# A change to a kernel

A Trainium2 kernel in raw Bass. Each change is traced through the code before it is run; then its result is given, and at the end why.

## The inputs

From the reference program:

~~~python
kernel_name = 'mk_decoder_postln_d2_seqx_r4_00c96a'
~~~

The reference program's inputs, by name, type and shape:

~~~text
x: float32 [16, 256, 256]
ctx_1024: float32 [16, 256, 256]
itok_BxSx64_0_2047: int32 [16, 256, 64]
L0_attn_W_in: float32 [256, 1024]
L0_attn_conv_w: float32 [512, 4]
L0_attn_conv_b: float32 [512]
L0_attn_W_xproj: float32 [512, 96]
L0_attn_W_dt: float32 [64, 512]
L0_attn_b_dt: float32 [512]
L0_attn_A_log: float32 [512, 16]
L0_attn_Dp: float32 [512]
L0_attn_W_out: float32 [512, 256]
L0_xattn_W_q: float32 [256, 256]
L0_xattn_W_kv_down: float32 [128, 256]
L0_xattn_W_kv_up: float32 [512, 128]
L0_xattn_W_out: float32 [256, 256]
L0_ffn_ln1_g: float32 [256]
L0_ffn_ln1_b: float32 [256]
L0_ffn_w1: float32 [1024, 256]
L0_ffn_b1: float32 [1024]
L0_ffn_ln2_g: float32 [1024]
L0_ffn_ln2_b: float32 [1024]
L0_ffn_w2: float32 [256, 1024]
L0_ffn_b2: float32 [256]
L1_attn_head_mask: float32 [16]
L1_attn_qkv_w: float32 [768, 256]
L1_attn_qkv_b: float32 [768]
L1_attn_fc_w: float32 [256, 256]
L1_attn_fc_b: float32 [256]
L1_xattn_Wq: float32 [256, 1024]
L1_xattn_Wkv: float32 [256, 2048]
L1_xattn_Wo: float32 [1024, 256]
L1_xattn_bo: float32 [256]
L1_ffn_router_w: float32 [256, 8]
L1_ffn_w_gate: float32 [8, 256, 128]
L1_ffn_w_up: float32 [8, 256, 128]
L1_ffn_w_down: float32 [8, 128, 256]
L1_ffn_ws_gate: float32 [256, 256]
L1_ffn_ws_up: float32 [256, 256]
L1_ffn_ws_down: float32 [256, 256]
~~~

## The kernel

This version passes the check below. Parts that the changes do not touch are left out, as marked.

~~~python
from contextlib import ExitStack
import numpy as np
import concourse.bass as bass
from concourse import mybir
F32 = mybir.dt.float32
BF16 = mybir.dt.bfloat16
I32 = mybir.dt.int32
ALU = mybir.AluOpType
ACT = mybir.ActivationFunctionType
AX = mybir.AxisListType.X
P = 128
B, T, D = 16, 256, 256
TT = T // P
KD = D // P
DI, NS, TAPS, RANK = 512, 16, 4, 64
M = DI // P
# ... lines 17 to 22 left out
FF = 1024
KF = FF // P
# ... lines 25 to 44 left out
def at(i, per, n):
    return i * per + n
def merged(first, second, order):
    ahead, turns = order
    pieces = {"x": first, "y": second}
    next(first), next(second)
    for _ in range(ahead):
        next(first)
# ... lines 53 to 59 left out
        self.eng, self.sem, self.i, self.per, self.n = eng, sem, i, per, 0
# ... lines 61 to 66 left out
        self.did(ins)
        self.settle()
    def close(self):
        assert self.n == self.per, f"steps per sequence: {self.n}, stated {self.per}"
X_STEPS = 55
END_STEPS = 5
DIGIT_STEPS = 8
DT_STEPS = 6
Y_STEPS = 38
A_STEPS = 5
AY_STEPS = 3
# ... lines 78 to 84 stand in the diff
    ("wout", (P, M, D), F32),
    ("wq0", (P, KD, 512), F32), ("wdown0", (P, KD, P), F32), ("wk0", (P, 512), F32),
    ("wv0", (P, D), F32), ("wo0", (P, KD, D), F32),
    ("ln1g", (P, D), F32), ("ln1b", (P, D), F32), ("fb2", (P, D), F32),
    ("wq1", (P, KD, 512), F32), ("wk1", (P, KD, 512), F32), ("wv1", (P, KD, D), F32),
    ("vb1", (P, D), F32), ("wo1", (P, KD, D), F32), ("ob1", (P, D), F32),
    ("ob2", (P, D), F32), ("selx", (P, 8, P), BF16), ("tri", (P, E, E), F32),
    ("router", (P, KD, E), F32),
]
FIRST = 21
def build(nc, dram, out):
    ctx = ExitStack()
    with ctx:
        def sb(name, shape, dt=F32):
            return ctx.enter_context(nc.sbuf_tensor(name, list(shape), dt))
        def sem(name):
            return ctx.enter_context(nc.semaphore(name))
        W = {name: sb(name, shape, dt) for name, shape, dt in RESIDENT}
        w1q = sb("w1q", (P, KD, FF), BF16)
        w2q = sb("w2q", (P, KF, D), BF16)
        wide = sb("wide", (P, 6144))
        down = sb("down", (P, KM * D))
        wq2, wk2, wv2 = (wide[:, 2048 * n:2048 * n + 2048].rearrange("p (k f) -> p k f", k=KD) for n in range(3))
        wgate, wup = (wide[:, 2560 * n:2560 * n + 2560].rearrange("p (k f) -> p k f", k=KD) for n in range(2))
        wo2 = down[:, 0:8 * D].rearrange("p (k d) -> p k d", d=D)
        wmoe = down[:].rearrange("p (k d) -> p k d", d=D)
        wscale = sb("wscale", (P, 8))
        epsc = sb("epsc", (P, 1))
        onec = sb("onec", (P, 1))
        aneg = sb("aneg", (P, UNITS, 2))
        xh = sb("xh", (P, 2, TT, D))
        xTx = sb("xTx", (P, KD, T))
        xTy = sb("xTy", (P, KD, T))
        ctxT = sb("ctxT", (P, 2, KD, T))
        idx = sb("idx", (P, P), I32)
        cntq = sb("cntq", (P, TT, T), BF16)
        cntk = sb("cntk", (P, TT, T), BF16)
        mask = sb("mask", (P, TT, T), BF16)
        VP0, VP1 = sb("VP0", (P, TT, VW)), sb("VP1", (P, TT, VW))
        nm0, nm1 = sb("nm0", (P, TT, P)), sb("nm1", (P, TT, P))
        shiftb = sb("shiftb", (P, TT, P), BF16)
        shiftT = sb("shiftT", (P, T), BF16)
        rmax = sb("rmax", (P, TT, 2, 8))
# ... lines 128 to 135 stand in the diff
        kbp, hmp, augp = sb("kbp", (P, 2, 4)), sb("hmp", (P, 2, 4)), sb("augp", (P, 2, 4))
        qbh = sb("qbh", (P, 4))
        hmq = sb("hmq", (P, 4))
        EARLY = 11792
        RX, RY = EARLY + 5632, 9216
        region_x = sb("region_x", (P, RX))
        region_y = sb("region_y", (P, RY))
        def carve(region, size, start, shape, dt=F32):
            n = int(np.prod(shape))
            words = n if dt != BF16 else n // 2
            assert start + words <= size, (start, shape)
# ... lines 147 to 158 left out
        xc, zs, conv = in_x(EARLY, (M, T)), in_x(EARLY + 1024, (M, T)), in_x(EARLY + 2048, (M, T))
        taps = [in_x(EARLY + 3072 + 512 * k, (2, T)) for k in range(TAPS - 1)]
        yT, csb = in_x(2048, (M, T)), in_x(EARLY + 5120, (2, T))
        bsb = in_x(1536, (2, T))
        dtr = in_x(4096, (T,))
        sp_x, sp_e, sp_l = conv, in_x(EARLY + 3072, (M, T)), in_x(EARLY + 4096, (M, T))
        sp_u = in_x(0, (M, T))
# ... lines 166 to 173 left out
        fh, qb, qT, hn = in_x(0, (TT, FF)), in_x(2048, (TT, FF), BF16), in_x(3072, (KF, T), BF16), in_x(4096, (TT, D))
# ... lines 175 to 182 left out
        scratch = nc.dram_tensor("rows_of_dt", (2, 2, P, M * T), F32)
        ps = ctx.enter_context(nc.psum_tensor("ps", [P, 8, 512], F32))
        def bank(n, a=None):
            ap = ps[:, n, :]
            return ap.rearrange("p (a b) -> p a b", a=a or 2)
# ... lines 188 to 199 left out
        cnt_ps, cnt_sb, cntT, cnt_max, cntk_ps, cntk_sb = (
            sem("cnt_ps"), sem("cnt_sb"), sem("cntT"), sem("cnt_max"), sem("cntk_ps"), sem("cntk_sb"))
# ... lines 202 to 208 left out
        class Stream:
            def __init__(self, tag, sums, versions, norms):
                self.sums, self.versions, self.norms = sums, versions, norms
                self.sum_ps, self.sum_read = sem(tag + "_sum_ps"), sem(tag + "_sum_read")
                self.x_ready, self.xT_ps, self.xT_ready = sem(tag + "_x_ready"), sem(tag + "_xT_ps"), sem(tag + "_xT_ready")
                self.var_ready, self.rstd_guess = sem(tag + "_var_ready"), sem(tag + "_rstd_guess")
                self.stats, self.mv = sb(tag + "_stats", (P, TT, 2, 6)), sb(tag + "_mv", (P, TT, 2))
                self.lnv, self.rstd, self.nt = sb(tag + "_lnv", (P, TT)), sb(tag + "_rstd", (P, TT)), sb(tag + "_nt", (P, TT))
        X, Y = Stream("x", 3, 3, 5), Stream("y", 3, 2, 3)
        f_q, f_qT_ps, f_qT, f_h_ps, f_h, f_gelu = (
            sem("f_q"), sem("f_qT_ps"), sem("f_qT"), sem("f_h_ps"), sem("f_h"), sem("f_gelu"))
        r_ps, r_max, r_exp, r_w, wT_ps, wT_sb = (
            sem("r_ps"), sem("r_max"), sem("r_exp"), sem("r_w"), sem("wT_ps"), sem("wT_sb"))
        gate_ps, up_ps, w_ps, gu_silu, moe_t, moe_h = (
            sem("gate_ps"), sem("up_ps"), sem("w_ps"), sem("gu_silu"), sem("moe_t"), sem("moe_h"))
        batch_done = sem("batch_done")
        b_sb, dbx_pool = sem("b_sb"), sem("dbx_pool")
        class Attention:
            def __init__(self, tag, base, masked=False, first_pair=0, VP=None, NM=None, place=None, other_keys=0):
                self.base, self.masked, self.first_pair = base, masked, first_pair
                self.VP, self.NM = VP, NM
                if place:
                    self.QT, self.KT = place(0, (4, T)), (place(1024, (4, T)), place(other_keys, (4, T)))
                    self.PT, self.junk = place(2048, (8, TT, T)), place(2048, (8, T))
                    self.OTu = self.QT
                    self.On, self.OT = place(6144, (TT, D)), place(6656, (KD, T))
                    self.ckvT = place(7168, (T,))
                    self.rinv = sb(tag + "_rinv", (P, TT, 4, 4))
                    self.oT_ps, self.norm = sem(tag + "_oT_ps"), sem(tag + "_norm")
                    self.on_ps, self.oT = sem(tag + "_on_ps"), sem(tag + "_oT")
# ... lines 239 to 264 left out
        def _(sp):
            def store_rows(i, what, src, half):
                rows = scratch[i % 2, what][:, 512 * half:512 * half + 512]
                return sp.dma_start(rows, src[:, 2 * half:2 * half + 2].rearrange("p m t -> p (m t)"))
            def spread_rows(i, what, k, dst):
                m, e, j = k // 8, k // 4 % 2, k % 4
                first = 32 * j + 16 * e
                rows = scratch[i % 2, what][first:first + 16, T * m:T * m + T]
                return sp.dma_start(dst, rows.unsqueeze(1).to_broadcast([16, 8, T]))
# ... lines 274 to 287 left out
            def first_half(i):
# ... lines 289 to 297 left out
                for k in range(UNITS):
# ... lines 299 to 304 left out
                    if k >= SLOTS:
                        sp.wait_ge(decay_ready, at(i, UNITS, k - SLOTS + 1))
                    spread_rows(i, 0, k, dt_rep[k % SLOTS]).then_inc(rep_dt[k % SLOTS], 16)
                    yield
                    if k == 4:
                        sp.wait_ge(cnt_ps, at(i, 4, 4))
                    if k >= SLOTS and k % 4 == 3:
                        sp.wait_ge(dbx_pool, at(i, UNITS // 4, (k - SLOTS) // 4 + 1))
                    elif k >= SLOTS:
                        sp.wait_ge(dbx, at(i, 24, (k - SLOTS) // 4 * 3 + k % 4 + 1))
                    if k == 0 or k == UNITS // 2:
                        sp.wait_ge(dt_stored[1], at(i, 32, 16 if k == 0 else 32))
                    spread_rows(i, 1, k, dtx_rep[k % SLOTS]).then_inc(rep_dtx[k % SLOTS], 16)
                    if k == 12:
                        yield
                        if i >= 2:
                            sp.wait_ge(stored, 16 * (i - 1))
                        if i:
                            load_x(i)
                yield
                sp.wait_ge(decay_ready, at(i, UNITS, UNITS))
                sp.wait_ge(dbx, at(i, 24, 24))
                sp.wait_ge(dbx_pool, at(i, UNITS // 4, UNITS // 4))
                for row, name in ((fb1, "fb1"), (ln2g, "ln2g"), (ln2b, "ln2b")):
                    sp.dma_start(row, dram[name]).then_inc(rows_loaded, 16)
                yield
                if i + 1 < B:
                    sp.wait_ge(digit_step, at(i, DIGIT_STEPS, DIGIT_STEPS))
                    load_choices(i + 1)
                    sp.wait_ge(att0.proj, at(i, 4, 4))
                    load_xT(i + 1)
            def second_half(i):
# ... lines 337 to 355 left out
                sp.wait_ge(batch_done, i + 1)
# ... lines 357 to 380 left out
        def _(pe):
            mm, tr = nc.tensor.matmul, nc.tensor.transpose
            pe.wait_ge(setup_v, 2)
            pe.wait_ge(w_first, 16 * FIRST)
            mm(ps[:, 0, 0:2], W["ones"][:], wscale[:, 0:2], start=True, stop=True).then_inc(setup_t, 1)
            pe.wait_ge(setup_v, 4)
            def x_transposed(S, ready, version, nth, b, src):
                pe.wait_ge(ready, version)
                for tt in range(TT):
                    for k in range(KD):
                        last = tr(ps[:, b, k * T + tt * P:k * T + (tt + 1) * P],
                                  src[:, tt, k * P:(k + 1) * P], W["ident"][:])
                last.then_inc(S.xT_ps, 1)
                pe.wait_ge(S.xT_ready, nth)
            def counted(i, first, last):
                for r in range(first, last):
# ... lines 397 to 400 left out
                    for q in range(32 * r, 32 * r + 32):
                        ins = mm(ps[0:32, 3, (q % 32) * 16:(q % 32) * 16 + 16],
                                 oh_hi[:, q, :], oh_lo[:, q, :], start=True, stop=True)
                    ins.then_inc(cnt_ps, 1)
            def counts_turned(i):
                yield
                pe.wait_ge(cnt_sb, at(i, 4, 4))
                psb = ps[:, 3, 0:T].bitcast(BF16)
                for lo in range(16):
                    last = tr(psb[:, lo * 32:lo * 32 + 32], cnt[0:32, :, lo], W["identb"][0:32, 0:32])
                last.then_inc(cntT, 1)
            def counts_by_key(i):
                yield
                pe.wait_ge(cnt_max, i + 1)
                keys = ps[:, 3, T:2 * T].bitcast(BF16).rearrange("p (k q) -> p k q", q=T)
                for qt in range(TT):
                    for kt in range(TT):
                        last = tr(keys[:, kt, qt * P:(qt + 1) * P], cntq[:, qt, kt * P:(kt + 1) * P], W["identb"][:])
                last.then_inc(cntk_ps, 1)
            def projected(i, n):
                for m in (2 * n, 2 * n + 1):
                    for k in range(KD):
                        last = mm(bank(n)[:, m % 2, :], W["win"][:, k, m * P:(m + 1) * P],
                                  xTx[:, k, :], start=(k == 0), stop=(k == KD - 1))
                last.then_inc(xz, 1)
            def low_rank(i):
                yield
                for k in range(M):
                    pe.wait_ge(silu_x, at(i, 2, k // 2 + 1))
                    last = mm(ps[0:RANK + 2 * NS, 0, 0:T], W["wx"][:, k, :], xc[:, k, :], start=(k == 0), stop=(k == M - 1))
                last.then_inc(xdbl, 1)
                for half in range(2):
                    yield
                    if half == 0:
# ... lines 435 to 441 stand in the diff
                pe.wait_ge(silu_z, i + 1)
# ... lines 443 to 455 stand in the diff
                for n in range(UNITS // 4):
                    yield
                    if n == 0:
                        pe.wait_ge(dt_x, at(i, 2, 1))
                        if i:
                            pe.wait_ge(X.sum_read, at(i - 1, 3, 3))
                    if n == 4:
                        pe.wait_ge(y_done, at(i, 2, 1))
                    pe.wait_ge(hc_ready, at(i, UNITS, 4 * n + 4))
                    m, e = n // 2 % 2, n % 2
                    for half in range(2):
                        for j in range(4):
                            last = mm(bank(0)[32 * j:32 * j + 32, m, :], W["sely"][:, e, :],
# ... lines 469 to 472 left out
                for tt in range(TT):
                    for m in range(M):
                        last = mm(bank(1)[:, tt, :], yT[:, m, tt * P:(tt + 1) * P], W["wout"][:, m, :],
                                  start=(m == 0), stop=(m == M - 1))
                last.then_inc(X.sum_ps, 1)
            def latent(i):
# ... lines 479 to 482 left out
                for k in range(KD):
                    last = mm(ps[:, 3, 0:T], W["wdown0"][:, k, :], ctxT[:, i % 2, k, :], start=(k == 0), stop=(k == KD - 1))
# ... lines 485 to 487 left out
                for t, b in enumerate((0, 0, 2, 2)):
                    last = mm(bank(b)[:, t % 2, :], W["wk0"][:, t * P:(t + 1) * P], att0.ckvT, start=True, stop=True)
                last.then_inc(att0.proj, 1)
                for tt in range(TT):
                    last = mm(bank(3)[:, tt, :], att0.ckvT[:, tt * P:(tt + 1) * P], W["wv0"][:], start=True, stop=True)
# ... lines 493 to 496 left out
                for t, b in enumerate((1, 1, 0, 0)):
                    for k in range(KD):
                        last = mm(bank(b)[:, t % 2, :], W["wq0"][:, k, t * P:(t + 1) * P], xTx[:, k, :],
                                  start=(k == 0), stop=(k == KD - 1))
                last.then_inc(att0.proj, 1)
                yield
                pe.wait_ge(att0.evac, at(i, 3, 3))
                pe.wait_ge(att0.vevac, at(i, 1, 1))
                yield from narrow_attention(i, att0, W["wo0"], X)
            def narrow_attention(i, a, wo, S):
                b0 = a.base
                for u in range(8):
                    yield
                    t, b = u // 2, a.pair_bank(u)
                    if u == 1 and not a.masked:
                        pe.wait_ge(a.vevac, at(i, 2, 2))
                    if u >= 2:
# ... lines 514 to 521 stand in the diff
                            last = mm(ps[:, b + j, qt * T:(qt + 1) * T], a.QT[r, t, qt * P:(qt + 1) * P], a.KT[u % 2][r, t, :],
                                      start=not a.masked, stop=not a.masked or qt == TT - 1)
                    last.then_inc(a.s_ps, 1)
                yield
                pe.wait_ge(a.rmax, at(i, 8, 8))
                for qt in range(TT):
                    last = tr(ps[:, b0, qt * P:(qt + 1) * P], a.NM[:, qt, :], W["ident"][:])
                last.then_inc(a.shift_ps, 1)
                yield
                pe.wait_ge(a.shifted, i + 1)
                ready = a.weighed if a.masked else a.probs
                def scores(n):
# ... lines 534 to 536 left out
                    for kt in range(TT):
                        for j in range(2):
                            r = slice(64 * j, 64 * j + 64)
                            last = mm(ps[:, a.sT_bank(n + j), kt * T:(kt + 1) * T], a.KT[e][r, t, kt * P:(kt + 1) * P],
                                      a.QT[r, t, :], start=True, stop=True)
                            if kt == TT - 1:
                                last.then_inc(a.sT_ps, 1)
                def times_v(t):
# ... lines 545 to 547 left out
                    for kt in range(TT):
                        for g in range(4):
                            n, h = 4 * t + 2 * (g % 2) + g // 2, 4 * g + t
                            last = mm(ps[32 * g:32 * g + 32, b0, t % 2 * T:(t % 2 + 1) * T],
                                      a.VP[:, kt, 17 * h:17 * h + 32], a.PT[:, n % 8, kt, :],
                                      start=(kt == 0), stop=(kt == TT - 1))
# ... lines 554 to 564 left out
                for qt in range(TT):
                    for t in range(4):
                        last = tr(ps[:, b0 + 1 + qt, t * P:(t + 1) * P], a.OTu[:, t, qt * P:(qt + 1) * P], W["ident"][:])
                    last.then_inc(a.oT_ps, 1)
                yield
                for qt in range(TT):
                    pe.wait_ge(a.norm, at(i, 2, qt + 1))
                    for k in range(KD):
                        last = tr(ps[:, b0 + 3, k * T + qt * P:k * T + (qt + 1) * P], a.On[:, qt, k * P:(k + 1) * P],
                                  W["ident"][:])
# ... lines 575 to 577 left out
                for tt in range(TT):
                    for k in range(KD):
                        last = mm(bank(b0)[:, tt, :], a.OT[:, k, tt * P:(tt + 1) * P], wo[:, k, :],
                                  start=(k == 0), stop=(k == KD - 1))
                last.then_inc(S.sum_ps, 1)
            def ffn(i):
                more = i + 1 < B
                for n in range(2):
                    yield
                    if more:
                        if n == 0:
                            pe.wait_ge(xT_loaded, at(i + 1, 16, 16))
                            pe.wait_ge(X.sum_read, at(i, 3, 2))
                        projected(i + 1, n)
                psb = ps[:, 3, :].bitcast(BF16).rearrange("p (a b) -> p a b", b=T)
                for tt in range(TT):
                    yield
                    pe.wait_ge(f_q, at(i, 4, tt + 1))
                    for k in range(KD):
                        last = tr(psb[:, k, tt * P:(tt + 1) * P], qb[:, tt, k * P:(k + 1) * P], W["identb"][:])
                last.then_inc(f_qT_ps, 1)
                yield
                pe.wait_ge(f_qT, at(i, 3, 1))
                if more:
                    pe.wait_ge(taps_sb, at(i + 1, 2, 2))
                for tt in range(TT):
                    if tt:
                        yield
                    for half in range(2):
                        for k in range(KD):
                            last = mm(ps[:, 2 * tt + half, :], qT[:, k, tt * P:(tt + 1) * P],
                                      w1q[:, k, half * 512:(half + 1) * 512], start=(k == 0), stop=(k == KD - 1))
                    last.then_inc(f_h_ps, 1)
                yield
                if more:
                    pe.wait_ge(f_h, at(i, TT, 2))
                    projected(i + 1, 2)
                    projected(i + 1, 3)
                    yield from low_rank(i + 1)
                    pe.wait_ge(silu_z, i + 2)
                    yield from counted(i + 1, 0, 2)
                else:
                    yield from [None] * 6
                for tt, b in enumerate((3, 2)):
                    yield
                    if more and tt == 0:
                        pe.wait_ge(cnt_sb, at(i + 1, 4, 2))
                    pe.wait_ge(f_q, at(i, 4, tt + 3))
                    for k in range(KF):
                        last = tr(ps[:, b, :].bitcast(BF16).rearrange("p (k t) -> p k t", t=P)[:, k, :],
                                  qb[:, tt, k * P:(k + 1) * P], W["identb"][:])
                    last.then_inc(f_qT_ps, 1)
                for tt in range(TT):
                    yield
                    if more and tt == 0:
                        pe.wait_ge(dt_x, at(i + 1, 2, 1))
                    pe.wait_ge(f_qT, at(i, 3, tt + 2))
                    for k in range(KF):
                        last = mm(bank(0)[:, tt, :], qT[:, k, tt * P:(tt + 1) * P], w2q[:, k, :],
                                  start=(k == 0), stop=(k == KF - 1))
                last.then_inc(X.sum_ps, 1)
                if more:
                    yield from c_and_b(i + 1)
                    yield from counted(i + 1, 2, 4)
                    yield from counts_turned(i + 1)
                else:
                    yield from [None] * 4
            def self_attention(i):
# ... lines 646 to 649 left out
                for n, (first, w) in enumerate(((4, W["wq1"]), (6, W["wk1"]))):
                    yield
                    for t in range(4):
                        for k in range(KD):
                            last = mm(bank(first + t // 2)[:, t % 2, :], w[:, k, t * P:(t + 1) * P], xTy[:, k, :],
# ... lines 655 to 658 left out
                for tt in range(TT):
                    for k in range(KD):
                        last = mm(bank(4)[:, tt, :], xTy[:, k, tt * P:(tt + 1) * P], W["wv1"][:, k, :],
# ... lines 662 to 666 left out
            def cross_attention(i):
# ... lines 668 to 671 left out
                for n, b in enumerate((5, 6, 7, 5)):
# ... lines 673 to 675 left out
                    for t in (2 * n, 2 * n + 1):
                        for k in range(KD):
                            last = mm(bank(b)[:, t % 2, :], wk2[:, k, t * P:(t + 1) * P], ctxT[:, i % 2, k, :],
                                      start=(k == 0), stop=(k == KD - 1))
                    last.then_inc(a.proj, 1)
                for n, b in enumerate((6, 7, 5, 6)):
# ... lines 682 to 686 left out
                    for k in range(KD):
                        last = mm(ps[:, b, :], ctxT[:, i % 2, k, n // 2 * P:(n // 2 + 1) * P],
# ... lines 689 to 693 left out
                for n, b in enumerate((4, 5, 6, 4)):
# ... lines 695 to 699 left out
                    for t in (2 * n, 2 * n + 1):
                        for k in range(KD):
                            last = mm(bank(b)[:, t % 2, :], wq2[:, k, t * P:(t + 1) * P], xTy[:, k, :],
# ... lines 703 to 706 left out
                for u in range(8):
                    yield
                    if u >= 2:
                        pe.wait_ge(a.rsum, at(i, 8, u - 1))
                    for qt in range(TT):
                        for g in range(2):
                            r = slice(64 * g, 64 * g + 64)
                            last = mm(ps[:, a.pair_bank(u) + g, qt * T:(qt + 1) * T], QT2[r, u, qt * P:(qt + 1) * P],
                                      KT2[r, u, :], start=True, stop=True)
                    last.then_inc(a.s_ps, 1)
                yield
                pe.wait_ge(a.shift, i + 1)
                turned_shift = ps[:, 4, 0:P].bitcast(BF16)
                for qt in range(TT):
                    last = tr(turned_shift[:, qt * P:(qt + 1) * P], shiftb[:, qt, :], W["identb"][:])
                last.then_inc(a.shift_ps, 1)
                yield
                pe.wait_ge(a.shifted, i + 1)
                def scores(n):
                    t = n // 2
                    both = [(slice(64 * g, 64 * g + 64), a.sT_bank(n + g)) for g in range(2)]
                    if n >= 2:
                        pe.wait_ge(a.probs, at(i, 16, n - 1))
                    for kt in range(TT):
                        for r, b in both:
                            mm(ps[:, b, kt * T:(kt + 1) * T], KT2[r, t, kt * P:(kt + 1) * P], QT2[r, t, :],
                               start=True, stop=False)
                        for r, b in both:
                            last = mm(ps[:, b, kt * T:(kt + 1) * T], W["selx"][r, t, :], shiftT[r, :], start=False, stop=True)
                            if kt == TT - 1:
                                last.then_inc(a.sT_ps, 1)
                def times_v(t):
# ... lines 739 to 741 left out
                    for kt in range(TT):
                        for g in range(2):
                            n, h = 2 * t + g, 8 * g + t
                            last = mm(ps[64 * g:64 * g + 64, 4, t % 2 * T:(t % 2 + 1) * T],
                                      VV[:, kt, 64 * h:64 * h + 64], PT64[:, n % WSLOTS, kt, :],
                                      start=(kt == 0), stop=(kt == TT - 1))
# ... lines 748 to 760 left out
                for tt in range(TT):
                    if tt:
                        yield
                    for k in range(8):
                        last = mm(bank(5)[:, tt, :], OT2[:, k, tt * P:(tt + 1) * P], wo2[:, k, :],
                                  start=(k == 0), stop=(k == 7))
                last.then_inc(Y.sum_ps, 1)
            def moe(i):
                yield
                x_transposed(Y, Y.x_ready, at(i, 2, 2), at(i, 3, 3), 7, xh[:, i % 2])
                for tt in range(TT):
                    for k in range(KD):
                        last = mm(ps[:, 6, tt * E:(tt + 1) * E], xTy[:, k, tt * P:(tt + 1) * P], W["router"][:, k, :],
                                  start=(k == 0), stop=(k == KD - 1))
                last.then_inc(r_ps, 1)
                def tiles(c):
                    return (8, 9) if c == 0 else (2 * c - 2, 2 * c - 1)
                def gate_or_up(c, b, w):
                    for j, f in enumerate(tiles(c)):
                        for k in range(KD):
                            last = mm(bank(b)[:, j, :], w[:, k, f * P:(f + 1) * P], xTy[:, k, :],
                                      start=(k == 0), stop=(k == KD - 1))
# ... lines 783 to 789 stand in the diff
                gate_or_up(0, 4, wgate).then_inc(gate_ps, 1)
                yield
                gate_or_up(0, 5, wup).then_inc(up_ps, 1)
                yield
                pe.wait_ge(r_exp, i + 1)
                gate_or_up(1, 6, wgate).then_inc(gate_ps, 1)
                yield
                gate_or_up(1, 7, wup).then_inc(up_ps, 1)
                yield
# ... lines 799 to 805 stand in the diff
                pe.wait_ge(moe_t, at(i, 5, 1))
                weights(1, 5).then_inc(w_ps, 1)
                yield
                pe.wait_ge(gu_silu, at(i, 5, 2))
                gate_or_up(2, 6, wgate).then_inc(gate_ps, 1)
                yield
                pe.wait_ge(moe_t, at(i, 5, 2))
                gate_or_up(2, 7, wup).then_inc(up_ps, 1)
                weights(2, 4).then_inc(w_ps, 1)
                yield
                pe.wait_ge(moe_h, at(i, 4, 1))
                gate_or_up(3, 5, wgate).then_inc(gate_ps, 1)
# ... lines 818 to 835 left out
                for tt in range(TT):
                    if tt:
                        yield
                    for n, f in enumerate(order):
                        last = mm(bank(7)[:, tt, :], mhT[:, f, tt * P:(tt + 1) * P], wmoe[:, f, :],
# ... lines 841 to 864 left out
        def _(act):
# ... lines 866 to 880 left out
            def xT_copy(S, dst, b, nth):
                act.wait_ge(S.xT_ps, nth)
                f(dst[:], bank(b), ACT.Copy).then_inc(S.xT_ready, 1)
            def count_copy(i, r):
                act.wait_ge(cnt_ps, at(i, 4, r + 1))
                f(cnt[0:32, 32 * r:32 * r + 32, :], ps[0:32, 3, :].rearrange("p (q l) -> p q l", l=16),
                  ACT.Copy).then_inc(cnt_sb, 1)
            def conv_products(i, half):
# ... lines 889 to 891 left out
                for j in range(2):
# ... lines 893 to 895 left out
                    for k in range(TAPS - 1):
                        late = TAPS - 1 - k
                        last = f(taps[k][:, j, late:T], bank(half)[:, j, 0:T - late], ACT.Copy,
# ... lines 899 to 908 left out
            def dt_rank(i):
                act.wait_ge(xdbl, at(i, 3, 1))
                f(dtr[0:RANK + 2 * NS, :], ps[0:RANK + 2 * NS, 0, 0:T], ACT.Copy).then_inc(dtr_sb, 1)
            def c_copy(i):
                act.wait_ge(xdbl, at(i, 3, 2))
                f(csb, bank(1), ACT.Copy).then_inc(c_sb, 1)
                act.wait_ge(xdbl, at(i, 3, 3))
                f(bsb, bank(2), ACT.Copy).then_inc(b_sb, 1)
            def softplus_parts(i, half):
                ms = slice(2 * half, 2 * half + 2)
                table(EXP_LN)
                act.wait_ge(dt_ps, at(i, 2, half + 1))
                for m in (2 * half, 2 * half + 1):
                    last = f(sp_x[:, m, :], bank(half)[:, m % 2, :], ACT.Identity, bias=W["bdt"][:, m:m + 1])
# ... lines 923 to 946 left out
            def latent(i, c):
                yield
                act.wait_ge(att0.proj, at(i, 4, 1))
                f(att0.ckvT, ps[:, 3, 0:T], ACT.Copy).then_inc(att0.evac, 1)
# ... lines 951 to 961 left out
                f(heads(VP0), bank(3).rearrange("p t (h d) -> p t h d", d=16), ACT.Copy).then_inc(att0.vevac, 1)
# ... lines 963 to 966 left out
                f(att0.QT[:, 0:2, :], bank(1), ACT.Copy, scale=0.25)
                f(att0.QT[:, 2:4, :], bank(0), ACT.Copy, scale=0.25).then_inc(att0.evac, 1)
                yield from narrow_attention(i, att0)
            def narrow_attention(i, a):
                b0 = a.base
                def output(t):
                    act.wait_ge(a.pv, at(i, 4, t + 1))
                    f(a.OTu[:, t, :], bank(b0)[:, t % 2, :], ACT.Copy).then_inc(a.o, 1)
# ... lines 975 to 989 left out
                f(a.OT, bank(b0 + 3), ACT.Copy).then_inc(a.oT, 1)
            def ffn(i, c):
# ... lines 992 to 1004 left out
                f(qT[:, 0:KD, :], ps[:, 3, :].bitcast(BF16).rearrange("p (k t) -> p k t", t=T)[:, 0:KD, :],
                  ACT.Copy).then_inc(f_qT, 1)
# ... lines 1007 to 1030 left out
                for tt, b in enumerate((3, 2)):
                    yield
                    act.wait_ge(f_qT_ps, at(i, 3, tt + 2))
                    f(qT[:, :, tt * P:(tt + 1) * P], ps[:, b, :].bitcast(BF16).rearrange("p (k t) -> p k t", t=P),
                      ACT.Copy).then_inc(f_qT, 1)
# ... lines 1036 to 1053 left out
            def cross_attention(i, c):
                a = att2
                for n, b in enumerate((5, 6, 7, 5)):
                    yield
                    act.wait_ge(a.proj, at(i, 12, n + 1))
                    f(KT2[:, 2 * n:2 * n + 2, :], bank(b), ACT.Copy).then_inc(a.kevac, 1)
# ... lines 1060 to 1062 left out
                for n, b in enumerate((6, 7, 5, 6)):
                    yield
                    act.wait_ge(a.proj, at(i, 12, n + 5))
                    f(VV[:, n // 2, n % 2 * 512:(n % 2 + 1) * 512], ps[:, b, :], ACT.Copy).then_inc(a.vevac, 1)
                yield
                xT_copy(Y, xTy, 7, at(i, 3, 2))
                for n, b in enumerate((4, 5, 6, 4)):
                    yield
                    act.wait_ge(a.proj, at(i, 12, n + 9))
                    f(QT2[:, 2 * n:2 * n + 2, :], bank(b), ACT.Copy, scale=0.125).then_inc(a.evac, 1)
                def output(j):
                    act.wait_ge(a.pv, at(i, 8, 2 * j + 2))
                    f(OT2[:, 2 * j:2 * j + 2, :], bank(4), ACT.Copy).then_inc(a.o, 1)
                for u in range(8):
# ... lines 1077 to 1081 left out
                    for qt in range(TT):
                        for g in range(2):
                            last = f(junk2[:, 4 * (u % 2) + 2 * qt + g], ps[:, a.pair_bank(u) + g, qt * T:(qt + 1) * T], ACT.Exp,
                                     bias=rmax[:, qt, g, u:u + 1], accum_out=rsum[:, qt, g, u:u + 1])
# ... lines 1086 to 1092 left out
                f(shiftT[:], ps[:, 4, 0:P].bitcast(BF16), ACT.Copy).then_inc(a.shifted, 1)
# ... lines 1094 to 1108 left out
            def moe(i, c):
# ... lines 1110 to 1113 left out
                act.wait_ge(r_max, i + 1)
                for tt in range(TT):
                    last = f(route[:, 0, tt, :], ps[:, 6, tt * E:(tt + 1) * E], ACT.Exp, bias=rs2[:, 0, tt:tt + 1])
                last.then_inc(r_exp, 1)
                for n, b in enumerate((4, 6, 6, 5, 4)):
                    yield
                    table(SILU_SET)
                    act.wait_ge(gate_ps, at(i, 5, n + 1))
                    if n >= 2:
                        act.wait_ge(moe_t, at(i, 5, n - 1))
                    f(sg[:, n % 2], bank(b), ACT.Silu).then_inc(gu_silu, 1)
# ... lines 1125 to 1131 stand in the diff
                for r in range(4):
                    count_copy(0, r)
                for half in range(2):
                    conv_products(0, half)
                gates(0)
                for half in range(2):
                    conv_half(0, half)
                dt_rank(0)
                for half in range(2):
                    softplus_parts(0, half)
                c_copy(0)
# ... lines 1143 to 1191 left out
        def _(v):
# ... lines 1193 to 1231 left out
            for buf, value in ((VP0, 1.0), (VP1, 1.0), (nm0, 0.0), (nm1, 0.0), (shiftb, 0.0), (wsplit, 0.0)):
# ... lines 1233 to 1273 left out
            def quantised(i, c, src, width, wcol):
# ... lines 1275 to 1280 left out
                for tt in range(TT):
# ... lines 1282 to 1284 left out
                    ts(qb[:, tt, 0:width], src[:, tt, :], -ROUND, None, ALU.add).then_inc(f_q, 1)
# ... lines 1286 to 1303 left out
            def masks(i):
# ... lines 1305 to 1307 left out
                for t in range(TT):
                    cp(as4(cntq)[:, t], counts[:, t])
                    last = ts(as4(mask)[:, t], counts[:, t], 0.0, MASKED, ALU.is_equal, ALU.mult)
                last.then_inc(cnt_max, 1)
# ... lines 1312 to 1314 left out
            def dt_half(c, i, half):
                ms = slice(2 * half, 2 * half + 2)
# ... lines 1317 to 1326 left out
            def mamba(i, c, before, dt_steps):
# ... lines 1328 to 1341 left out
                def gate(pair):
                    v.wait_ge(y_ps, at(i, 8, 4 * pair + 4))
                    y = bank(0)
                    for m in range(2):
                        c.did(stt(y[:, m, :], xc[:, 2 * pair + m, :], W["dp"][:, 2 * pair + m:2 * pair + m + 1], y[:, m, :],
# ... lines 1347 to 1387 left out
            def narrow_attention(i, c, a, copy_values):
# ... lines 1389 to 1409 left out
                for qt in range(TT):
                    v.wait_ge(a.oT_ps, at(i, 2, qt + 1))
                    o = ps[:, b0 + 1 + qt, :].rearrange("p (t g r) -> p t g r", g=4, r=32)
                    c.link(nc.vector.reciprocal(a.rinv[:, qt], o[:, :, :, 16]))
                    tt_(a.On[:, qt, :].rearrange("p (g t d) -> p t g d", g=4, t=4), o[:, :, :, 0:16],
                        a.rinv[:, qt].unsqueeze(3).to_broadcast([P, 4, 4, 16]), ALU.mult).then_inc(a.norm, 1)
# ... lines 1416 to 1486 left out
            def cross_attention(i, c):
# ... lines 1488 to 1496 left out
                part = lambda n: shiftb[:].rearrange("p q (g r) -> p q g r", r=64)[:, :, :, 8 * n:8 * n + 8]
# ... lines 1498 to 1507 left out
            def moe(i, c):
# ... lines 1509 to 1533 left out
                part = lambda n: wsplit[:, :, 8 * n:8 * n + 8]
# ... lines 1535 to 1552 left out
                yield from residual_norm(Y, i, c, 3, 3, bank(7), batch_done)
# ... lines 1554 to 1587 left out
def layouts(a):
    n = {k: np.asarray(v) for k, v in a.items()}
    def tiles(w):
        return np.ascontiguousarray(w.reshape(-1, P, w.shape[1]).transpose(1, 0, 2))
    def columns(w):
        return np.ascontiguousarray(w.reshape(-1, P).T)
    def rows(w):
        return np.ascontiguousarray(np.broadcast_to(w.reshape(1, -1), (P, w.size)))
    def heads16(w):
        o = np.zeros((w.shape[0], 4, 4, 32), w.dtype)
# ... lines 1598 to 1603 left out
    def by_unit(w):
        t = w.reshape(M, 4, 2, 16, 2, 8).transpose(3, 5, 0, 2, 1, 4)
        return np.ascontiguousarray(t).reshape(P, UNITS, 2)
# ... lines 1607 to 1610 left out
    hm = np.repeat(n["L1_attn_head_mask"], 16)
# ... lines 1612 to 1614 left out
    bf = np.dtype(mybir.dt.np(BF16))
    pick = np.zeros((P, 2), np.float32)
# ... lines 1617 to 1619 left out
    aug, selx = np.zeros((P, 4), np.float32), np.zeros((P, 8, P), np.float32)
    for t in range(4):
        aug[16 + t::32, t] = 1
    for t in range(8):
        for part in range(3):
            selx[8 * part + t::64, t] = 1
    sely = np.zeros((P, 2, 32), np.float32)
    for p in range(P):
        for s in range(2):
            sely[p, s, 16 * s + p // 8] = 1
    rep = np.zeros((P, 4, P), np.float32)
    for r in range(2 * NS):
        rep[RANK + r, r // 8, r % 8::8] = 1
    tri = np.zeros((P, E, E), np.float32)
    for e in range(E):
        tri[:, e, :e] = 1
    return {
        "x": x.reshape(B, TT, P, D),
        "xT": np.ascontiguousarray(x.transpose(0, 2, 1)).reshape(B, KD, P, T),
        "ctxT": np.ascontiguousarray(n["ctx_1024"].transpose(0, 2, 1)).reshape(B, KD, P, T),
# ... lines 1640 to 1646 stand in the diff
        "iota": np.tile(np.arange(32, dtype=np.float32), (P, 1)).astype(bf),
        "half": np.repeat(np.float32([0, 16]), SEL).reshape(P, 1), "ones": np.ones((P, P), np.float32), "tri": tri,
        "aug": aug, "pick": pick, "selx": selx.astype(bf), "sely": sely,
        "wq0": tiles(heads16(n["L0_xattn_W_q"].T)), "wdown0": tiles(n["L0_xattn_W_kv_down"].T),
        "wk0": heads16(kup[:D].T), "wv0": np.ascontiguousarray(kup[D:].T), "wo0": tiles(n["L0_xattn_W_out"].T),
        "ln1g": rows(n["L0_ffn_ln1_g"]), "ln1b": rows(n["L0_ffn_ln1_b"]), "fb1": rows(n["L0_ffn_b1"]),
        "ln2g": rows(n["L0_ffn_ln2_g"]), "ln2b": rows(n["L0_ffn_ln2_b"]), "fb2": rows(n["L0_ffn_b2"]),
        "wq1": tiles(heads16(qkv[:, 0].reshape(D, D).T)), "wk1": tiles(heads16(qkv[:, 1].reshape(D, D).T)),
        "wv1": tiles(qkv[:, 2].reshape(D, D).T),
        "qb1": per_head(qkvb[:, 0]), "kb1": per_head(qkvb[:, 1]), "hm1": per_head(hm),
        "vb1": rows(qkvb[:, 2]), "hmv1": rows(hm),
        "wo1": tiles(n["L1_attn_fc_w"].T), "ob1": rows(n["L1_attn_fc_b"]),
        "wq2": tiles(heads64(n["L1_xattn_Wq"])), "wk2": tiles(heads64(n["L1_xattn_Wkv"][:, :1024])),
        "wv2": tiles(n["L1_xattn_Wkv"][:, 1024:]), "wo2": tiles(pairs(n["L1_xattn_Wo"])), "ob2": rows(n["L1_xattn_bo"]),
        "router": tiles(n["L1_ffn_router_w"]),
        "wgate": tiles(np.concatenate([experts(n["L1_ffn_w_gate"]), n["L1_ffn_ws_gate"]], 1)),
        "wup": tiles(np.concatenate([experts(n["L1_ffn_w_up"]), n["L1_ffn_ws_up"]], 1)),
        "wmoe": tiles(np.concatenate([n["L1_ffn_w_down"].reshape(E * FE, D), n["L1_ffn_ws_down"]], 0)),
    }
def kernel(**inputs):
# ... lines 1667 to 1670 left out
    for name, a in layouts(inputs).items():
        a = np.ascontiguousarray(a)
        arrays[f"in_{name}"] = a
        dram[name] = nc.dram_tensor(f"in_{name}", a.shape, mybir.dt.from_np(a.dtype), kind="ExternalInput").ap()
# ... lines 1675 to 1678 left out
~~~

## The check

Each version is built for the chip and then run in the instruction-level simulator with its race detector on. The run must end, and the outputs must be finite and agree with the reference within bounds. A version can fail by a data race, a semaphore race, a deadlock, NaN or inf, wrong values, a read of memory that it has not written, or a refusal by the build. The simulator fills memory that was never written with NaN and refuses most reads of bytes that still belong to an earlier tile. The race detector takes semaphore waits and drains, with what follows from them, as order. Queue order serves between TensorE's matmuls and transposes, except in the row-tile case below; on another engine it does not order a compute instruction's write after an earlier compute instruction's read, whatever the distance. It also counts as data races, when nothing orders them, two engines on one PSUM bank and 32-partition quadrant, reads included; two matmuls from different row tiles of one tiling mode into one bank and quadrant; and two Pool instructions in which different Q7 cores both read or both write the same 16 partitions, the cores being counted from each operand's start partition. A wait on an engine's compute instruction covers its earlier compute instructions. Most reads of SBUF or PSUM bytes last written under another tensor's name are refused, padding included.

## Change 1, to the kernel above

~~~diff
--- before.py
+++ after.py
@@ -78,7 +78,7 @@
 RESIDENT = [
     ("win", (P, KD, 2 * DI), F32), ("convw", (P, M, TAPS), F32), ("convb", (P, M), F32),
     ("alog", (P, UNITS, 2), F32), ("wx", (P, M, RANK + 2 * NS), F32), ("rep", (P, 4, P), F32),
-    ("wdt", (RANK, DI), F32), ("bdt", (P, M), F32), ("dp", (P, M), F32),
+    ("wdt", (RANK + 2 * NS, DI), F32), ("bdt", (P, M), F32), ("dp", (P, M), F32),
     ("ident", (P, P), F32), ("identb", (P, P), BF16), ("ones", (P, P), F32),
     ("iota", (P, 32), BF16), ("half", (P, 1), F32), ("sely", (P, 2, 32), F32),
     ("aug", (P, 4), F32), ("pick", (P, 2), F32), ("qb1", (P, 4), F32), ("kb1", (P, 4), F32), ("hm1", (P, 4), F32),
@@ -128,8 +128,8 @@
         rsum = sb("rsum", (P, TT, 2, 8))
         route = sb("route", (P, 5, TT, E))
         rs2 = sb("rs2", (P, 4, TT))
-        wsplit = sb("wsplit", (P, TT, 32), BF16)
-        wT = sb("wT", (32, T), BF16)
+        wsplit = sb("wsplit", (P, TT, P), BF16)
+        wT = sb("wT", (P, T), BF16)
         spare = sb("spare", (P, 32))
         small = sb("small", (P, 8, TT))
         kba = sb("kba", (P, 4))
@@ -435,7 +435,7 @@
                         pe.wait_ge(dtr_sb, i + 1)
                     for m in (2 * half, 2 * half + 1):
                         last = mm(bank(half)[:, m % 2, :], W["wdt"][:, m * P:(m + 1) * P],
-                                  dtr[0:RANK, :], start=True, stop=True)
+                                  dtr[0:RANK + 2 * NS, :], start=True, stop=True)
                     last.then_inc(dt_ps, 1)
             def c_and_b(i):
                 yield
@@ -443,13 +443,13 @@
                 pe.wait_ge(dtr_sb, i + 1)
                 pe.wait_ge(dt_x, at(i, 2, 2))
                 for half in range(2):
-                    last = mm(bank(1)[:, half, :], W["rep"][RANK:RANK + 2 * NS, 2 + half, :],
-                              dtr[RANK:RANK + 2 * NS, :], start=True, stop=True)
+                    last = mm(bank(1)[:, half, :], W["rep"][0:RANK + 2 * NS, 2 + half, :],
+                              dtr[0:RANK + 2 * NS, :], start=True, stop=True)
                 last.then_inc(xdbl, 1)
                 yield
                 for half in range(2):
-                    last = mm(bank(2)[:, half, :], W["rep"][RANK:RANK + 2 * NS, half, :],
-                              dtr[RANK:RANK + 2 * NS, :], start=True, stop=True)
+                    last = mm(bank(2)[:, half, :], W["rep"][0:RANK + 2 * NS, half, :],
+                              dtr[0:RANK + 2 * NS, :], start=True, stop=True)
                 last.then_inc(xdbl, 1)
             def mamba(i):
                 yield from counts_by_key(i)
@@ -514,8 +514,11 @@
                         pe.wait_ge(a.rmax, at(i, 8, u - 1))
                     if a.masked:
                         pe.wait_ge(cnt_max, i + 1)
-                        for j in range(2):
-                            mm(ps[:, b + j, :], W["identb"][:], mask[:].rearrange("p q k -> p (q k)"), start=True, stop=False)
+                        for first in range(2):
+                            for j in range(2):
+                                r = slice(64 * j, 64 * j + 64)
+                                mm(ps[:, b + (first + j) % 2, :], W["identb"][r, :],
+                                   mask[r].rearrange("p q k -> p (q k)"), start=(first == 0), stop=False)
                     for qt in range(TT):
                         for j in range(2):
                             r = slice(64 * j, 64 * j + 64)
@@ -783,7 +786,7 @@
                     return last
                 def weights(c, b):
                     for j, e in enumerate(tiles(c)):
-                        last = mm(bank(b)[:, j, :], W["selx"][0:32, e, :], wT[:], start=True, stop=True)
+                        last = mm(bank(b)[:, j, :], W["selx"][:, e, :], wT[:], start=True, stop=True)
                     return last
                 yield
                 pe.wait_ge(wide_moe, at(i, 32, 32))
@@ -799,7 +802,7 @@
                 pe.wait_ge(gu_silu, at(i, 5, 1))
                 pe.wait_ge(r_w, i + 1)
                 for tt in range(TT):
-                    last = tr(ps[0:32, 4, 0:P].bitcast(BF16)[:, tt * P:(tt + 1) * P], wsplit[:, tt, :], W["identb"][:])
+                    last = tr(ps[:, 4, 0:P].bitcast(BF16)[:, tt * P:(tt + 1) * P], wsplit[:, tt, :], W["identb"][:])
                 last.then_inc(wT_ps, 1)
                 yield
                 pe.wait_ge(wT_sb, i + 1)
@@ -1125,7 +1128,7 @@
                     if n == 1:
                         yield
                         act.wait_ge(wT_ps, i + 1)
-                        f(wT[:], ps[0:32, 4, 0:P].bitcast(BF16), ACT.Copy).then_inc(wT_sb, 1)
+                        f(wT[:], ps[:, 4, 0:P].bitcast(BF16), ACT.Copy).then_inc(wT_sb, 1)
                 yield
                 rstd_guess_of(Y, i, c, 3)
             def all_first():
@@ -1640,7 +1643,7 @@
         "idx": np.ascontiguousarray(n["itok_BxSx64_0_2047"].reshape(B, TT, P, SEL).transpose(0, 1, 3, 2)).reshape(B, P, P),
         "w1": tiles(n["L0_ffn_w1"].T), "w2": tiles(n["L0_ffn_w2"].T),
         "win": tiles(n["L0_attn_W_in"]), "wx": tiles(wx), "rep": rep,
-        "wdt": n["L0_attn_W_dt"], "wout": tiles(n["L0_attn_W_out"]),
+        "wdt": np.concatenate([n["L0_attn_W_dt"], np.zeros((2 * NS, DI), np.float32)], 0), "wout": tiles(n["L0_attn_W_out"]),
         "convw": tiles(n["L0_attn_conv_w"]), "convb": columns(n["L0_attn_conv_b"]),
         "bdt": columns(n["L0_attn_b_dt"]), "alog": by_unit(n["L0_attn_A_log"]), "dp": columns(n["L0_attn_Dp"]),
         "ident": np.eye(P, dtype=np.float32), "identb": np.eye(P, dtype=np.float32).astype(bf),
~~~

### Trace

1. The hunks, in order.
- `wdt` grows from (64, 512) to (96, 512): RANK + 2·NS = 64 + 32 = 96.
- `wsplit` grows from (P, TT, 32) to (P, TT, 128) bf16; `wT` from (32, T) to (128, T).
- The dt matmuls contract over `dtr[0:96]`; banks 0 and 1, `dt_ps`.
- `c_and_b` contracts `rep[0:96]` against `dtr[0:96]` instead of rows 64:96; banks 1 and 2, `xdbl`.
- The mask preload goes from two K=128 matmuls to four K=64 matmuls over banks b and b+1.
- `weights` contracts `selx[:, e, :]` with `wT` over 128 rows.
- The `wsplit` transposes write all 128 partitions of bank 4, words 0:128; `wT_ps`.
- The ScalarE copy into `wT` reads 128 partitions of bank 4; `wT_sb`.
- The host pads `wdt` with 32 zero rows.
No wait or increment is added or removed.

2. Space. `wdt` keeps 512 × 4 = 2048 bytes per partition. `wT` keeps 256 × 2 = 512 bytes. `wsplit` goes from 2 × 32 × 2 = 128 to 2 × 128 × 2 = 512 bytes. Growth is 384 bytes per partition; the total cannot be formed, since several constants are left out.

3. The dt matmuls. Are rows 64:96 of `dtr` written and finite? `dt_rank` runs `f(dtr[0:RANK + 2 * NS, :], ps[0:RANK + 2 * NS, 0, 0:T], ACT.Copy).then_inc(dtr_sb, 1)`, one instruction covering all 96 rows under the name of `region_x`. TensorE waits `pe.wait_ge(dtr_sb, i + 1)` at half 0: value 1 for i = 0, 9 for i = 8, 16 for i = 15. The host array is (64 + 32, 512), matching the new RESIDENT shape. Rows 64:96 of `wdt` are zero, so they add 0 × finite. Both operands start at partition 0 with K = 96. The sum is unchanged.

4. `c_and_b`. The host fills `rep[RANK + r, r // 8, r % 8::8] = 1` on a zero array, so rows 0:64 are zero, and `rep` is resident on all 128 partitions. The values stay the same. The new read is `dtr[0:64]`, ordered after its write by `pe.wait_ge(dtr_sb, i + 1)`. Can a later writer overwrite rows 0:64 before these matmuls finish? The next `dt_rank` waits `xdbl` at(i+1, 3, 1), an increment on a later TensorE matmul, which covers earlier ones. `hn = in_x(4096, (TT, D))` shares the words with `dtr` on all partitions; any wait that protected rows 64:96 is a wait on these same instructions or later ones, and so protects rows 0:64 too. A writer of those words confined to partitions 0:64 is not among the printed lines.

5. Row tiles around these matmuls. Before, `c_and_b` used a tile at row 64; now it starts at row 0, as do its neighbours: the `w2q` matmuls into bank 0 before it and the `counted` matmuls into bank 3 after it. The dt matmuls follow the `wx` matmuls behind the `dtr_sb` wait, which derives from `xdbl`. The change removes offset tiles here rather than adding them.

6. The mask preload, run by hand. With r0 = rows 0:64 and r1 = rows 64:128, and bank `b + (first + j) % 2`:
- A: first 0, j 0: r0, bank b, start=True.
- B: first 0, j 1: r1, bank b+1, start=True.
- C: first 1, j 0: r0, bank b+1, start=False.
- D: first 1, j 1: r1, bank b, start=False.
Each output is 128 partitions × 512 fp32, one full bank. The moving operand `mask[r]` is 64 partitions × 512 bf16, and the stationary `identb[r, :]` starts on the same partition.

7. Values of the preload. `identb[0:64, :]` transposed times `mask[0:64]` places mask rows 0:64 on output partitions 0:64 and zeros on 64:128; r1 does the reverse. Bank b gets A then D, bank b+1 gets B then C. Each sum equals the full mask if the writes land in order. The Trainium skill, PSUM — Partial Sum Buffer, states that a start matmul clears the bits of only its own bank, so B leaves bank b accumulating. The `mask` read is ordered by `pe.wait_ge(cnt_max, i + 1)`. The arithmetic holds.

8. Ordering of the preload. Do two row tiles write one bank and quadrant with nothing between them? B (row tile 64) and C (row tile 0) are adjacent, both 64 × 128 tiles, both writing all four quadrants of bank b+1. A and D do likewise on bank b. No `then_inc` sits on A or B and no wait lies between the four. The Trainium skill, PSUM — Partial Sum Buffer, states that different row tiles may not access one bank at the same time, that software must synchronise them, and that such a pair was measured to raise the collision error or give wrong sums. The check says queue order serves between TensorE instructions except across row tiles.

9. The score matmuls that follow. With `r = slice(64 * j, 64 * j + 64)` they write `ps[:, b + j, ...]`: j = 0 is row tile 0 into bank b, directly after D wrote bank b from row tile 64. In the passing code each bank saw one K=128 matmul, a different tiling mode, and then a single row tile: r0 for bank b, r1 for b+1. Now both banks receive both row tiles of the 64-row mode. The only increment, `last.then_inc(a.s_ps, 1)`, comes after all of them. This occurs at u = 0 of i = 0, again at u = 4 and u = 7, and for every i. The constructors of the attention objects are left out; `masks`, `cnt_max` and the diff's own edit show that a masked instance exists. The conflict is met on the first masked unit.

10. The `wsplit` transposes. Input `wsplit[:, tt, :]` is 128 × 128 bf16; output is 128 columns of bf16 at offset tt·128 in bank 4, even and word-aligned. Columns beyond the parts `wsplit[:, :, 8 * n:8 * n + 8]` come from the setup loop entry `(wsplit, 0.0)`; the memset line itself is left out. Partitions 32:128 of bank 4 are newly written; the earlier reader, the Silu of `bank(4)`, is covered by `pe.wait_ge(gu_silu, at(i, 5, 1))`. The `wT` copy waits `wT_ps`, and TensorE waits `wT_sb` before going on, which covers all quadrants.

11. `weights`. `selx[8 * part + t::64, t] = 1` sets rows 8·part + t and 64 + 8·part + t. Rows 64 and up meet `wT` rows 64:128, transposed from zeroed columns of `wsplit`, given parts that fitted in 32 columns before. The extra terms are 1 × 0. The previous read of `wT` by TensorE precedes the next `wT_ps` increment, which orders the overwrite.

12. Weighing. Steps 3, 4, 10 and 11 keep values and order. The 384 bytes could only matter at the build, and nothing printed suggests that margin. The fault of steps 8 and 9 holds on every schedule: matmuls from row tiles 0 and 64 write the same bank and quadrants with only queue order between them. The run is expected to stop there with a PSUM bank conflict reported as a data race.

Verdict before the run: it fails with a data race (chance of passing: 5 in 100).

### Result

The version failed with a data race.

~~~text
PsumBankConflict: PSUM bank conflict (core 0): PE WRITE(ps) and the earlier PE WRITE(ps) both use PSUM bank 1, partitions 0-31, and nothing orders them: the earlier instruction is PE instruction #271 and engine PE is only synchronized with PE instructions through #269. PSUM collision: two Tensor Engine matmuls from different row tiles (stationary operands at SBUF partitions 64 and 0, tiling mode 64x128) write the same PSUM bank quadrant (partitions 0-127 and 0-127) without ordering. The PE array runs different row tiles of one tiling mode concurrently; on trn2 this is NRT error 1004 (PSUM_COLLISION) at 4 or more fp32 columns per matmul and silently wrong sums at 1-2 columns.
Prior Instruction I-2833 :  PE Matmult out=[dt.float32@ps_set+512:[[4096, 128], [1, 512]]] in=[dt.bfloat16@mask_set+32768:[[512, 64], [1, 512]], dt.bfloat16@identb_set+8192:[[128, 64], [1, 128]]] start_tensor_calc=True stop_tensor_calc=False tile_size=(64, 128) tile_position=(64, 0) 
Current Instruction I-2834 :  PE Matmult out=[dt.float32@ps_set+512:[[4096, 128], [1, 512]]] in=[dt.bfloat16@mask_set:[[512, 64], [1, 512]], dt.bfloat16@identb_set:[[128, 64], [1, 128]]] start_tensor_calc=False stop_tensor_calc=False tile_size=(64, 128) tile_position=(0, 0) 
~~~

## Trying a fix

Steps 8 and 9 found this fault. I-2833 is B, from row tile 64, and I-2834 is C, from row tile 0, both into bank 1. PE is synchronized only through #269, so #271 is open. This repair orders the two turns and leaves each bank with the row tile that its scores use.

~~~diff
--- before.py
+++ after.py
@@ -227,4 +227,6 @@
             def __init__(self, tag, base, masked=False, first_pair=0, VP=None, NM=None, place=None, other_keys=0):
                 self.base, self.masked, self.first_pair = base, masked, first_pair
+                if masked:
+                    self.mask_ps = sem(tag + "_mask_ps")
                 self.VP, self.NM = VP, NM
                 if place:
@@ -518,6 +520,9 @@
                             for j in range(2):
                                 r = slice(64 * j, 64 * j + 64)
-                                mm(ps[:, b + (first + j) % 2, :], W["identb"][r, :],
-                                   mask[r].rearrange("p q k -> p (q k)"), start=(first == 0), stop=False)
+                                last = mm(ps[:, b + (first + j + 1) % 2, :], W["identb"][r, :],
+                                          mask[r].rearrange("p q k -> p (q k)"), start=(first == 0), stop=False)
+                            if first == 0:
+                                last.then_inc(a.mask_ps, 1)
+                                pe.wait_ge(a.mask_ps, at(i, 8, u + 1))
                     for qt in range(TT):
                         for j in range(2):
~~~

The first turn now puts r1 into bank b and r0 into bank b+1. The wait covers both, and the second turn swaps them, so each bank ends on the row tile of its scores. The count reaches 8 per sequence, 128 in all, and TensorE waits only for its own earlier increment, so no deadlock arises. The new risks are the unprinted semaphore total and a fault hidden behind the first; both look small. Chance of passing: 88 in 100.

The patched version passed the check.

The pass confirms that one wait between the turns orders both bank pairs, and that the new semaphore fits the build; it was not run on a chip. The patch cures the fault and keeps the K=64 preload. Per masked unit the second turn now starts only after both first-turn matmuls have finished. The other hunks passed only together.

## Why change 1 failed

Row tiles of one tiling mode run concurrently, so queue order does not separate their writes to one bank and quadrant; the rule is the message's and that of the Trainium skill, PSUM — Partial Sum Buffer. What protected these lines before was one K=128 matmul per bank, another tiling mode, after which the scores gave each bank one row tile.

A chip would be harmed too: at 512 columns that page gives error 1004.

The trace in hindsight. Steps 8 and 9 decided it, and they hold. The runs settle that the build found room for the 384 bytes (step 2) and that a masked instance runs (step 9, constructors left out). The other pairs of steps 8 and 9 were not reported, since the run stopped at the first conflict. In the patched version the wait orders the two turns, and the swapped banks put the row tile that differs from that of the scores before the wait in each bank. Step 4 rested on unseen writers of the `dtr` words; steps 10 and 11 on the unseen `wsplit` memset and part columns. The patched version keeps all of those edits, so its pass supports them, in the simulator only.

To carry over. When a matmul is split over row tiles, list bank, quadrants and operand start partition for each, and for the matmuls that follow: writes to one bank and quadrant from two row tiles of one tiling mode need an order between them that a semaphore wait or a drain gives. Otherwise, keep each bank and quadrant to one row tile.
